# Macaron block: expert feed-forward, attention, Toeplitz token mixing and channel mixing

A Trainium2 kernel in raw Bass, and a series of changes to it. Each change is traced through the code, then its result is given.

Every engine runs the same `schedule`; `put` counts each call for its engine, emits it only on that engine's own queue, and returns a token of semaphore and count. Later instructions order themselves by waiting for such tokens, and `Slot.free` holds the tokens of a buffer's last users. The generators in `side` (such as `prep`, `project` and `values`) are advanced by `step`, so a yield only decides where in the common order a `put` falls. `Pool.take` yields while the pool is empty, whereas a `Ring` or a direct index hands out a slot at once. The phases share `X`, the 16 `qk` tiles, eight PSUM banks and the carved tile `BIG`, with `fence` refreshing `big_free` from the counts of the four compute engines.

## The inputs

The reference program's inputs, by name, type and shape:

~~~text
L0_attn_x: float32 [8, 256, 128]
L0_attn_w_q: float32 [128, 128]
L0_attn_w_k: float32 [128, 128]
L0_attn_w_v: float32 [128, 128]
L0_attn_w_o: float32 [128, 128]
L0_ffn_W_in: float32 [128, 128]
L0_ffn_in_norm_w: float32 [128]
L0_ffn_Wr: float32 [8, 128]
L0_ffn_expert_bias: float32 [8]
L0_ffn_Wg: float32 [8, 512, 128]
L0_ffn_Wu: float32 [8, 512, 128]
L0_ffn_Wd: float32 [8, 128, 512]
L0_ffn_enorm_w: float32 [8, 128]
L0_ffn_out_norm_w: float32 [128]
L0_ffn_W_out: float32 [128, 128]
L1_attn_W_uv: float32 [128, 256]
L1_attn_W_o: float32 [128, 128]
L1_attn_rpe_in_w: float32 [1, 32]
L1_attn_rpe_hid_w: float32 [3, 32, 32]
L1_attn_rpe_ln_g: float32 [3, 32]
L1_attn_rpe_ln_b: float32 [3, 32]
L1_attn_rpe_out_w: float32 [32, 128]
L1_attn_decay_gamma: float32 [128]
L1_ffn_W_r: float32 [128, 128]
L1_ffn_W_k: float32 [128, 128]
L1_ffn_W_v: float32 [128, 128]
L1_ffn_mu_r: float32 [128]
L1_ffn_mu_k: float32 [128]
~~~

## The kernel

This version passes the check below. Parts that the changes do not touch are left out, as marked.

~~~python
from contextlib import ExitStack
import numpy as np
import concourse.bass as bass
from concourse import mybir
F32 = mybir.dt.float32
F32R = mybir.dt.float32r
I32 = mybir.dt.int32
ALU = mybir.AluOpType
ACT = mybir.ActivationFunctionType
AX = mybir.AxisListType
NT = 16
NB = 8
E = 8
NF = 4
NH = 16
BIGN = 13824
EPS_LN = 1e-5
EPS_RMS = float(np.finfo(np.float32).eps)
SMALL = {
    "X": [128, NT, 128], "ident": [128, 128], "ones": [128, 32], "half": [128, 16], "lower": [128, E, E],
    "w_in": [128, 128], "w_out": [128, 128], "w_r8": [128, E], "w_o": [128, 128], "w_v": [128, 128],
    "cw_r": [128, 128], "cw_k": [128, 128], "cw_v": [128, 128], "w_uv": [128, 256], "w_o1": [128, 128],
    "cols": [128, 16], "qcols": [128, 10], "ebias": [128, E], "BIG": [128, BIGN],
}
N_DMA = 64
ENGINES = ("sync", "gpsimd", "scalar", "vector", "tensor")
def flatten(waits):
    for w in waits:
        if isinstance(w, list):
            yield from flatten(w)
        elif w is not None:
            yield w
class Queue:
    def __init__(self, engine, eng, done, landed):
        self.engine, self.eng, self.done, self.landed = engine, eng, done, landed
        self.count = {e: 0 for e in ENGINES}
        self.dmas = 0
        self.reached = {}
    def wait(self, waits):
        need = {}
        for s, v in flatten(waits):
            if v > self.reached.get(s.name, 0):
                need[s.name] = (s, max(v, need.get(s.name, (s, 0))[1]))
        for name, (s, v) in need.items():
            self.eng.wait_ge(s, v)
            self.reached[name] = v
    def put(self, engine, emit, *waits):
        self.count[engine] += 1
        if engine == self.engine:
            self.wait(waits)
            emit(self.eng).then_inc(self.done[engine], 1)
        return (self.done[engine], self.count[engine])
    def dma(self, engine, dst, src, *waits):
        s = self.landed[self.dmas]
        self.dmas += 1
        if engine == self.engine:
            self.wait(waits)
            self.eng.dma_start(dst, src).then_inc(s, 16)
        return (s, 16)
    def now(self):
        return [(self.done[e], self.count[e]) for e in ("tensor", "vector", "scalar", "gpsimd") if self.count[e]]
class Slot:
    def __init__(self, t):
        self.t = t
        self.free = []
class Ring:
    def __init__(self, slots):
        self.slots, self.n = slots, -1
    def next(self):
        self.n += 1
        return self.slots[self.n % len(self.slots)]
class Pool:
    def __init__(self, slots):
        self.slots = list(slots)
    def take(self):
        while not self.slots:
            yield
        return self.slots.pop(0)
    def give(self, slot, readers):
        slot.free = readers
        self.slots.append(slot)
def step(gens):
    for g in list(gens):
        try:
            next(g)
        except StopIteration:
            if g in gens:
                gens.remove(g)
def drain(gen):
    while True:
        try:
            next(gen)
        except StopIteration as e:
            return e.value
def macaron_kernel(nc, a):
    with ExitStack() as ctx:
        m = memory(nc, ctx)
        done = {e: ctx.enter_context(nc.semaphore("done_" + e)) for e in ENGINES}
        landed = [ctx.enter_context(nc.semaphore(f"landed{i}")) for i in range(N_DMA)]
        block = ctx.enter_context(nc.Block())
        @block.sync
        def _(eng):
            schedule(Queue("sync", eng, done, landed), a, m)
        @block.gpsimd
        def _(eng):
            schedule(Queue("gpsimd", eng, done, landed), a, m)
        @block.scalar
        def _(eng):
            schedule(Queue("scalar", eng, done, landed), a, m)
        @block.vector
        def _(eng):
            schedule(Queue("vector", eng, done, landed), a, m)
        @block.tensor
        def _(eng):
            schedule(Queue("tensor", eng, done, landed), a, m)
def memory(nc, ctx):
    m = {}
    def sb(name, shape, dt=F32):
        m[name] = ctx.enter_context(nc.sbuf_tensor(name, shape, dt))
# ... lines 120 to 129 left out
    for i in range(16):
        sb(f"qk{i}", [128, 512], F32R)
    for i in range(3):
        sb(f"st6_{i}", [128, 4, 6])
# ... lines 134 to 137 left out
    for i in range(8):
        m[f"bank{i}"] = ctx.enter_context(nc.psum_tensor(f"bank{i}", [128, 512], F32))
    return m
def schedule(Q, a, m):
# ... lines 142 to 144 left out
    cw_r, cw_k, cw_v, w_uv, w_o1 = m["cw_r"], m["cw_k"], m["cw_v"], m["w_uv"], m["w_o1"]
    cols, qcols, ebias, BIG = m["cols"], m["qcols"], m["ebias"], m["BIG"]
    XN = [Slot(m[f"XN{i}"]) for i in range(2)]
    XT = [Slot(m[f"XT{i}"]) for i in range(2)]
    WG, WU, WD = ([[m[f"{w}{p}{e}"] for e in range(E)] for p in "hl"] for w in ("WG", "WU", "WD"))
    qk = [Slot(m[f"qk{i}"]) for i in range(16)]
    bank = [Slot(m[f"bank{i}"]) for i in range(8)]
    class Carve:
        def __init__(self):
            self.at = 0
        def take(self, n):
            r = BIG[:, self.at:self.at + n]
            self.at += n
            assert self.at <= BIGN, self.at
            return r
    x_in = [load("sync", X[:, 4 * c:4 * c + 4, :], a["x"][:, 4 * c:4 * c + 4, :]) for c in range(4)]
    l_id = load("scalar", ident[:, :], a["ident"])
    l_cols = load("scalar", cols[:, :], a["cols"])
    l_in = load("scalar", w_in[:, :], a["w_in"])
    l_r8 = load("scalar", w_r8[:, :], a["w_r8"])
    l_eb = load("scalar", ebias[:, :], a["expert_bias"].partition_broadcast(128))
    l_lo = load("scalar", lower[:, :, :], a["lower"])
    stage = Ring([Slot(BIG[:, 5120 + 512 * i:5120 + 512 * (i + 1)]) for i in range(4)])
    l_out = load("scalar", w_out[:, :], a["w_out"])
    l_qc = load("scalar", qcols[:, :], a["qcols"])
    l_wo = load("scalar", w_o[:, :], a["w_o"])
    l_wv = load("scalar", w_v[:, :], a["w_v"])
# ... lines 172 to 175 left out
    l_o1 = load("scalar", w_o1[:, :], a["w_o1"])
    m_ones = put("gpsimd", lambda e: e.memset(ones[:, :], 1.0))
    m_half = put("gpsimd", lambda e: e.memset(half[:, :], -0.5))
    w_ready = []
    for e_ in range(E):
        eng = "vector" if e_ == 0 else "gpsimd"
        toks = []
        for k, W in enumerate((WG, WU, WD)):
# ... lines 184 to 187 left out
            lo = lo[:, :] if k < 2 else lo[:, :, :].rearrange("p a b -> p (a b)")
            h = put("scalar", lambda e, hi=hi, src=st.t: e.activation(hi, src, ACT.Copy), ld)
            l = put(eng, lambda e, lo=lo, hi=hi, src=st.t: e.tensor_tensor(
                lo, src, hi.bitcast(F32), ALU.subtract), ld, h)
            st.free = [l]
            toks += [h, l]
        w_ready.append(toks)
    stat = [Slot(tuple(m[f"{n}{i}"] for n in ("st6_", "st2_", "var", "rs", "jk"))) for i in range(3)]
    stats_p = Pool(stat)
    xns, xts = Pool(XN), Pool(XT)
    last_x = [[x] for x in x_in]
    def rsqrt(dst, src, mul, eps, tmp, *waits):
        t = put("gpsimd", lambda e: e.tensor_scalar(tmp, src, mul, eps, ALU.mult, ALU.add), *waits)
        w = half[:, 0:tmp.shape[1]]
        return put("gpsimd", lambda e: e.tensor_tensor(dst, tmp, w, ALU.pow), t, m_half)
    def norm_rows(c, out, lag=1):
        s = yield from stats_p.take()
        st6, st2, var, rs, _ = s.t
        toks = []
        for t in range(4):
            b = put("vector", lambda e, t=t: e.bn_stats(st6[:, t, :], X[:, 4 * c + t, :]), last_x[c], s.free)
            toks.append(put("vector", lambda e, t=t: e.bn_aggr(st2[:, t, :], st6[:, t, :]), b))
            if lag > 1:
                yield
        r = rsqrt(rs[:, 0:4], st2[:, :, 1], 1.0, EPS_LN, var[:, 0:4], toks)
        yield from rest(lag)
        done = []
        for t in range(4):
            done.append(put("vector", lambda e, t=t: e.tensor_scalar(
                out.t[:, 128 * t:128 * t + 128], X[:, 4 * c + t, :], st2[:, t, 0:1], rs[:, t:t + 1],
                ALU.subtract, ALU.mult), r, toks, out.free))
        stats_p.give(s, done)
        return done
    def turn(src, bk, *waits, n=4):
        def emit(e):
            for t in range(n):
                m = e.transpose(bk.t[:, 128 * t:128 * t + 128], src[:, 128 * t:128 * t + 128], ident[:, :])
            return m
        return put("tensor", emit, bk.free, l_id, *waits)
    def rows(bk, lhs, rhs, *waits, n=4):
        w = rhs.shape[1]
        def emit(e):
            for t in range(n):
                m = e.matmul(bk.t[:, w * t:w * t + w], lhs(t), rhs, start=True, stop=True)
            return m
        return put("tensor", emit, bk.free, *waits)
    def rest(n):
        for _ in range(n):
            yield
    def turned_norm(c, xn, xt, bk, padded=False, lag=1):
        d = yield from norm_rows(c, xn, lag)
        yield from rest(lag)
        pool = bk
        bk = yield from pool.take()
        t = turn(xn.t, bk, d)
        xn.free = [t]
        dst = xt.t[:, :, 1:257] if padded else xt.t[:, :, :].rearrange("p a b -> p (a b)")[:, 0:512]
        src = bk.t[:, :].rearrange("p (a b) -> p a b", a=2) if padded else bk.t[:, :]
        yield
        ev = put("scalar", lambda e: e.activation(dst, src, ACT.Copy), t, xt.free)
        pool.give(bk, [ev])
        yield
        return ev
    def flat(xt):
        return xt.t[:, :, :].rearrange("p a b -> p (a b)")[:, 0:512]
    def ffn():
        cv = Carve()
        hi_t, lo_t = qk[0:2], qk[2:4]
        ahr, alr = Ring(qk[4:10]), Ring(qk[10:16])
        hrow = Slot(cv.take(512))
        hT = Slot(cv.take(512))
        sg = Ring([Slot(cv.take(512)) for _ in range(2)])
        av = Ring([Slot(cv.take(512)) for _ in range(2)])
        sq = [Slot(cv.take(512)) for _ in range(4)]
        assert cv.at <= 5120
        cv.at = 7168
        ow = [Slot(cv.take(512)) for _ in range(8)]
        acc = [Slot(cv.take(512)) for _ in range(2)]
        ssr = Slot(cv.take(512))
        gw = cv.take(960)
        gb = [gw[:, 32 * i:32 * i + 32].rearrange("p (t e) -> p t e", e=E) for i in range(8)]
        gc = [gw[:, 256 + 256 * i:512 + 256 * i].rearrange("p (t e j) -> p t e j", t=4, e=E) for i in range(2)]
        gsm = gw[:, 768:784]
        gates = [Slot(gw[:, 800 + 32 * i:832 + 32 * i].rearrange("p (t e) -> p t e", e=E)) for i in range(2)]
        sarr = [Slot(gw[:, 880 + 16 * i:896 + 16 * i]) for i in range(4)]
        for s in [hrow, hT] + sg.slots + av.slots + sq + ow + acc + [ssr]:
            s.free = list(big_free)
# ... lines 275 to 278 left out
        G, U, O = Ring(bank[0:2]), Ring(bank[2:4]), Ring(bank[4:6])
        misc = Pool(bank[6:8])
        h_ready, g_ready, acc_last = {}, {}, {}
        users = {}
        def prep(c):
            xt = yield from xts.take()
            ev = yield from turned_norm(c, XN[c % 2], xt, misc, lag=2)
            yield
            z = yield from misc.take()
# ... lines 288 to 301 left out
            for t in range(4):
                done.append(put("vector", lambda e, t=t: e.tensor_scalar(
                    hrow.t[:, 128 * t:128 * t + 128], z.t[:, 128 * t:128 * t + 128], rs[:, t:t + 1], None,
                    ALU.mult), r, hrow.free))
            stats_p.give(s, done)
            misc.give(z, done)
            yield from rest(2)
            bk = yield from misc.take()
            tt = turn(hrow.t, bk, done)
            hrow.free = [tt]
            yield
            f = put("scalar", lambda e: e.activation(hT.t, bk.t[:, :], ACT.Copy, scale=cols[:, 8:9]),
                    tt, l_cols, hT.free)
            misc.give(bk, [f])
            hi, lo = hi_t[c % 2], lo_t[c % 2]
            h = put("scalar", lambda e: e.activation(hi.t[:, :], hT.t, ACT.Copy), f, hi.free)
            yield
            l = put("vector", lambda e: e.tensor_tensor(lo.t[:, :], hT.t, hi.t[:, :].bitcast(F32), ALU.subtract),
# ... lines 320 to 362 left out
        def tail(c, hf, sqt, owt):
            yield from rest(2)
            bk = yield from misc.take()
            def emit(e):
                for j in range(4):
                    m = e.matmul(bk.t[32 * j:32 * j + 32, :], ones[:, :], sq[j].t, start=True, stop=True)
                return m
# ... lines 370 to 465 left out
        def halves(c, e_, f, v_, t2):
            ah, al = ahr.next(), alr.next()
            t3 = put("scalar", lambda e: e.activation(ah.t[:, :], v_.t, ACT.Copy), t2, ah.free)
            t4 = put("vector", lambda e: e.tensor_tensor(
                al.t[:, :], v_.t, ah.t[:, :].bitcast(F32), ALU.subtract), t3, al.free)
            v_.free = [t4]
            pending.append((c, e_, f, ah, al, [t3, t4]))
        def down(item):
            c, e_, f, ah, al, at = item
            if f == 0:
                state["O"] = O.next()
            ob = state["O"]
            def emit(e):
                e.matmul(ob.t[:, :], WD[0][e_][:, f, :], ah.t[:, :], start=(f == 0), stop=False)
                e.matmul(ob.t[:, :], WD[1][e_][:, f, :], ah.t[:, :], start=False, stop=False)
                return e.matmul(ob.t[:, :], WD[0][e_][:, f, :], al.t[:, :], start=False, stop=(f == NF - 1))
            tk = put("tensor", emit, at, ob.free if f == 0 else None, w_ready[e_])
            ah.free = al.free = [tk]
            if f == NF - 1:
                j = e_ % 4
                s1 = put("scalar", lambda e: e.activation(sq[j].t, ob.t[:, :], ACT.Square), tk, sq[j].free)
                os_ = ow[e_]
                s2 = put("scalar", lambda e: e.activation(os_.t, ob.t[:, :], ACT.Copy, scale=cols[:, e_:e_ + 1]),
                         tk, os_.free, l_cols)
                ob.free = [s1, s2]
                state.setdefault((c, e_ // 4), ([], []))
                state[(c, e_ // 4)][0].append(s1)
# ... lines 493 to 495 left out
        for c in range(4):
            for e_ in range(E):
                if e_ == 0 and c < 3:
                    side.append(prep(c + 1))
                for f in range(NF):
# ... lines 501 to 503 left out
                    def three(bk, W):
                        def emit(e):
                            e.matmul(bk.t[:, :], W[0][e_][:, fs], hi.t[:, :], start=True, stop=False)
                            e.matmul(bk.t[:, :], W[1][e_][:, fs], hi.t[:, :], start=False, stop=False)
                            return e.matmul(bk.t[:, :], W[0][e_][:, fs], lo.t[:, :], start=False, stop=True)
                        return emit
                    tg = put("tensor", three(g, WG), g.free, h_ready[c], w_ready[e_])
                    tu = put("tensor", three(u, WU), u.free)
                    s_, v_ = sg.next(), av.next()
                    t1 = put("scalar", lambda e, s_=s_, g=g: e.activation(s_.t, g.t[:, :], ACT.Silu), tg, s_.free)
# ... lines 514 to 531 left out
    def attention():
        cv = Carve()
        vaug = [Slot(cv.take(2048).rearrange("p (t h k) -> p t h k", t=4, h=NH)) for _ in range(2)]
        pt = Ring([Slot(cv.take(512)) for _ in range(8)])
        nmt = cv.take(1024).rearrange("p (q g k) -> p q g k", q=2, g=4)
        nm = [Slot(nmt[:, :, g, :]) for g in range(4)]
        os_ = Ring([Slot(cv.take(512)) for _ in range(2)])
        ccs = Ring([Slot(cv.take(512)) for _ in range(2)])
        cT = Slot(cv.take(512))
        rds = Ring([Slot(cv.take(16).rearrange("p (a j) -> p a j", j=4)) for _ in range(2)])
        wq = cv.take(512).rearrange("p (g k) -> p g k", g=4)
        wk = cv.take(512).rearrange("p (g k) -> p g k", g=4)
        l_wq = load("sync", wq, a["w_q"], big_free)
        l_wk = load("sync", wk, a["w_k"], big_free)
        ones_v = [put("gpsimd", lambda e, v=v: e.memset(v.t, 1.0), big_free) for v in vaug]
        zero_n = put("gpsimd", lambda e: e.memset(nmt, 0.0), big_free)
        for s in pt.slots + nm + os_.slots + ccs.slots + rds.slots + [cT]:
            s.free = list(big_free)
        vas = Pool(vaug)
        trips = Pool([Slot([qk[5 * i + k].t for k in range(5)]) for i in range(3)])
        for s in trips.slots:
            s.free = list(big_free)
        mx, stp, ob = Ring(bank[0:2]), Ring(bank[2:4]), bank[4]
        ms = Pool(bank[5:8])
        units = 8 * NT // 4
        ready, vready, lowered = {}, {}, {}
        red, exps, joined = {}, {}, {}
        def project(c):
            xt = yield from xts.take()
            xn = yield from xns.take()
            ev = yield from turned_norm(c, xn, xt, ms, lag=2)
            xns.give(xn, xn.free)
            yield
            bk = yield from ms.take()
            used = [rows(bk, lambda t: flat(xt)[:, 128 * t:128 * t + 128], w_v[:, :], ev, l_wv)]
            yield
            va = yield from vas.take()
            src = bk.t[:, :].rearrange("p (t h k) -> p (t h) k", t=4, h=NH)
            dst = va.t.rearrange("p t h k -> p (t h) k")[:, :, 0:8]
            v = put("scalar", lambda e: e.activation(dst, src, ACT.Copy), used, va.free, ones_v)
            ms.give(bk, [v])
            vready[c] = (va, v)
            yield
            for g in range(4):
                trip = yield from trips.take()
                got = []
                for k, w, lw in ((0, wq, l_wq), (1, wk, l_wk)):
                    dst = trip.t[k]
                    bk = yield from ms.take()
                    mm = put("tensor", lambda e: e.matmul(bk.t[:, :], w[:, g, :], flat(xt), start=True, stop=True),
                             ev, lw, bk.free)
                    used.append(mm)
                    yield
                    h = put("scalar", lambda e: e.activation(
                        dst[:, :], bk.t[:, :], ACT.Identity, scale=qcols[:, 3 * k:3 * k + 1],
                        bias=qcols[:, 3 * k + 2:3 * k + 3]), mm, trip.free, l_qc)
                    yield
                    l = put("vector", lambda e: e.scalar_tensor_tensor(
                        dst[:, :], bk.t[:, :], qcols[:, 3 * k + 1:3 * k + 2], dst[:, :].bitcast(F32),
                        ALU.mult, ALU.add), h)
                    ms.give(bk, [h, l])
                    got.append(l)
                    yield
                kt, got = trip.t[1], got[:1]
                for j in (1, 2):
                    got.append(put("scalar", lambda e: e.activation(
                        trip.t[1 + j][:, :], kt[:, :].bitcast(F32), ACT.Copy, scale=qcols[:, 6 + j:7 + j]),
                        l, trip.free))
                for j in (3, 0):
                    got.append(put("gpsimd", lambda e: e.tensor_tensor(
                        trip.t[1 + j][:, :], kt[:, :].bitcast(F32),
                        qcols[:, 6 + j:7 + j].broadcast_to([128, 512]), ALU.mult), l, got[1:], trip.free))
                ready[(c, g)] = (trip, got)
                yield
            xts.give(xt, used)
        def operands(u, j):
            c, g, hb = u // 8, u % 8 // 2, u % 2
            trip, tok = ready[(c, g)]
            return trip, tok, 256 * hb, trip.t[0], trip.t[1 + j]
        def maximum(u, j):
            _, tok, base, qs, ks = operands(u, j)
            bk, n = mx.next(), nm[u % 4]
            def emit(e):
                for q in range(2):
                    mm = e.matmul(bk.t[:, 256 * q:256 * q + 256], qs[:, base + 128 * q:base + 128 * q + 128],
                                  ks[:, base:base + 256], start=True, stop=True)
                return mm
            mm = put("tensor", emit, bk.free, tok)
            x = put("vector", lambda e: e.tensor_reduce(
                n.t[:, :, 32 * j + 24], bk.t[:, :].rearrange("p (q k) -> p q k", q=2), AX.X, ALU.max,
                negate=True), mm, n.free, zero_n)
            bk.free = [x]
            red.setdefault(u, []).append(x)
        def lower_queries(u):
            _, _, base, qs, _ = operands(u, 0)
            n = nm[u % 4]
            yield from rest(2)
            bk = yield from ms.take()
            def emit(e):
                for q in range(2):
                    mm = e.transpose(bk.t[:, 128 * q:128 * q + 128], n.t[:, q, :], ident[:, :])
                return mm
            tt = put("tensor", emit, red[u], bk.free)
            n.free = [tt]
            yield
            dst = qs[:, base:base + 256]
            ad = put("vector", lambda e: e.tensor_tensor(dst, dst.bitcast(F32), bk.t[:, 0:256], ALU.add), tt)
            ms.give(bk, [ad])
            lowered[u] = ad
        def weights(u, j):
            trip, _, base, qs, ks = operands(u, j)
            bk, p = stp.next(), pt.next()
            def emit(e):
                for k in range(2):
                    mm = e.matmul(bk.t[:, 256 * k:256 * k + 256], ks[:, base + 128 * k:base + 128 * k + 128],
                                  qs[:, base:base + 256], start=True, stop=True)
                return mm
            mm = put("tensor", emit, bk.free, lowered[u])
            x = put("scalar", lambda e: e.activation(p.t, bk.t[:, :], ACT.Exp, scale=8.0 ** -0.5), mm, p.free)
            bk.free = [x]
            if u % 2 == 1 and j == 3:
                trips.give(trip, [mm])
            exps.setdefault(u, []).append((x, p))
        def values(u):
            c, g, hb = u // 8, u % 8 // 2, u % 2
            va, v_done = vready[c]
            slots = [p for _, p in exps[u]]
            yield from rest(2)
            for k in range(2):
                def emit(e):
                    for j in range(4):
                        mm = e.matmul(ob.t[32 * j:32 * j + 32, 256 * hb:256 * hb + 256],
                                      va.t[:, 2 * hb + k, 4 * g + j, :], slots[j].t[:, 256 * k:256 * k + 256],
                                      start=(k == 0), stop=(k == 1), tile_position=(0, 32 * j))
                    return mm
                pv = put("tensor", emit, [x for x, _ in exps[u]], v_done, ob.free)
                if k == 0:
                    yield
            for p in slots:
                p.free = [pv]
            if hb == 1 and g == 3:
                vas.give(va, [pv])
            if hb == 0:
                return
            yield
            o = os_.next()
            ev = put("scalar", lambda e: e.activation(o.t, ob.t[:, :], ACT.Copy), pv, o.free)
            ob.free = [ev]
            yield from rest(2)
            bk = yield from ms.take()
            tt = turn(o.t, bk, ev)
            o.free = [tt]
            yield
            T = bk.t[:, :].rearrange("p (a j k) -> p a j k", a=4, j=4)
            if g == 0:
                joined[c] = (ccs.next(), [])
            cc, cc_done = joined[c]
            rd = rds.next()
            rc = put("vector", lambda e: e.reciprocal(rd.t, T[:, :, :, 8]), tt, rd.free)
            dst = cc.t.rearrange("p (a g j k) -> p a g j k", a=4, g=4, j=4)[:, :, g, :, :]
            sc = rd.t.unsqueeze(3).broadcast_to([128, 4, 4, 8])
            new = put("vector", lambda e: e.tensor_tensor(dst, T[:, :, :, 0:8], sc, ALU.mult), rc, tt, cc.free)
            rd.free = [new]
            ms.give(bk, [rc, new])
            cc_done.append(new)
            if g < 3:
                return
            yield from rest(2)
            bk = yield from ms.take()
            tt = turn(cc.t, bk, cc_done)
            cc.free = [tt]
            yield
            ev = put("scalar", lambda e: e.activation(cT.t, bk.t[:, :], ACT.Copy), tt, cT.free)
            ms.give(bk, [ev])
            yield from rest(2)
            bk = yield from ms.take()
            p = rows(bk, lambda t: cT.t[:, 128 * t:128 * t + 128], w_o[:, :], ev, l_wo)
            cT.free = [p]
            yield
            xc = X[:, 4 * c:4 * c + 4, :].rearrange("p t d -> p (t d)")
            x = put("vector", lambda e: e.tensor_tensor(xc, xc, bk.t[:, :], ALU.add), p, last_x[c])
            ms.give(bk, [x])
            last_x[c] = [x]
        side = [project(0)]
        for u in range(units + 2):
            if u % 8 == 0 and u < units - 8:
                side.append(project(u // 8 + 1))
            while u < units and (u // 8, u % 8 // 2) not in ready:
                step(side)
            for j in range(4):
# ... lines 722 to 733 left out
    def layer():
# ... lines 735 to 738 left out
        C = cv.take(768).rearrange("p (k f d) -> p k f d", k=3, f=2)
        small = cv.take(1200)
        sets = Pool([Slot(cv.take(4096)) for _ in range(2)])
        for s in sets.slots:
            s.free = list(big_free)
        P = Pool(bank)
# ... lines 745 to 760 left out
        lidx = load("sync", idx, a["idx"], big_free)
        om = put("vector", lambda e: e.tensor_scalar(cols[:, 12:14], cols[:, 10:12], -1.0, 1.0, ALU.mult, ALU.add),
                 l_cols, big_free)
        spectrum = []
        def kernel_spectrum(bufs):
# ... lines 766 to 776 left out
            yield
            def turn_h(src, *waits):
                bk = yield from P.take()
                def emit(e):
                    for t in range(2):
                        mm = e.transpose(bk.t[0:32, 128 * t:128 * t + 128], src[:, t, :], ident[:, :])
                    return mm
                tt = put("tensor", emit, bk.free, l_id, *waits)
                yield
                ev = put("scalar", lambda e: e.activation(hT, bk.t[0:32, 0:256], ACT.Copy), tt)
                P.give(bk, [ev])
                yield
                return ev
# ... lines 790 to 825 left out
            for k in range(3):
                bk = yield from P.take()
                def emit(e):
                    for f in range(2):
                        for t in range(2):
                            src = ft if k == 0 else ct
                            col = (256 if k == 2 else 0) + 128 * f
                            mm = e.matmul(bk.t[:, 128 * f:128 * f + 128], src[:, t, col:col + 128], Tt[:, t, :],
                                          start=(t == 0), stop=(t == 1))
                    return mm
# ... lines 836 to 880 left out
        def toeplitz(c, B):
            uv = B.t[:, 0:1024].rearrange("p (t k) -> p t k", t=4)
            VF = [B.t[:, 1024 + 256 * i:1280 + 256 * i] for i in range(4)]
            PF = [B.t[:, 2048 + 256 * i:2304 + 256 * i] for i in range(4)]
            tm = [B.t[:, 3072 + 256 * i:3328 + 256 * i] for i in range(2)]
            Y = B.t[:, 3584:4096].rearrange("p (t d) -> p t d", t=4)
# ... lines 887 to 904 left out
            for f in range(2):
                bk = yield from P.take()
                def emit(e):
                    for i in range(2):
                        for t in range(2):
                            mm = e.matmul(b2(bk.t[:, 256 * i:256 * i + 256]),
                                          ft[:, t, 256 * i + 128 * f:256 * i + 128 * f + 128],
                                          uv.rearrange("p (b j) k -> p b j k", j=2)[:, :, t, 128:256],
                                          start=(t == 0), stop=(t == 1))
                    return mm
# ... lines 915 to 924 left out
            for f in range(2):
# ... lines 926 to 930 left out
                y1 = put("vector", lambda e: e.tensor_tensor(b2(PF[2 + f]), b2(im_), cb(2), ALU.mult), w, B.free)
                y2 = put("gpsimd", lambda e: e.tensor_tensor(b2(tm[1]), b2(re_), cb(1), ALU.mult), w, B.free, pr)
                yield
                x3 = put("vector", lambda e: e.tensor_tensor(PF[f], PF[f], tm[0], ALU.add), x1, x2)
# ... lines 935 to 937 left out
            bk = yield from P.take()
            def emit(e):
                for i in range(2):
                    for f in range(4):
                        mm = e.matmul(bk.t[:, 256 * i:256 * i + 256], it[:, f, 128 * i:128 * i + 128], PF[f],
                                      start=(f == 0), stop=(f == 3))
                return mm
            mm = put("tensor", emit, pr, lit, bk.free)
            yield
            ys = []
# ... lines 948 to 957 left out
            xt = yield from xts.take()
            ev = put("scalar", lambda e: e.activation(flat(xt), bk.t[:, :], ACT.Copy), tt, xt.free)
            P.give(bk, [ev])
            yield
# ... lines 962 to 971 left out
        def chain(c):
            B = yield from sets.take()
            yield from channel_mix(c, B)
            yield from toeplitz(c, B)
            yield from channel_mix(c, B)
            sets.give(B, B.free)
# ... lines 978 to 986 left out
    def fence():
        big_free[:] = Q.now()
# ... lines 989 to 996 left out
def _tables():
    n = 256
    j = np.arange(n)[:, None]
    f = np.arange(n)[None, :]
    ang = 2.0 * np.pi * ((j * f) % 512) / 512.0
    re, im = np.cos(ang), -np.sin(ang)
    alt = np.where(np.arange(n) % 2 == 0, 1.0, -1.0)
    fim = im.copy()
    fim[:, 0] = alt
    cre = re.copy()
    cre[:, 0] = alt
    c2 = -im
    c2[:, 0] = 0.0
    dft = np.concatenate([re, fim], 1)
    dft_c = np.concatenate([c2, cre], 1)
    w = np.full((n, 1), 2.0 / 512)
    w[0] = 1.0 / 512
    ire = w * re.T
    iim = (2.0 / 512) * im.T
    iim[0] = alt / 512
    idft = np.concatenate([ire, iim], 0)
    split = lambda m: np.ascontiguousarray(m.reshape(-1, 128, m.shape[1]).transpose(1, 0, 2)).astype(np.float32)
    e = np.arange(8)
    low = np.broadcast_to((e[None, :] < e[:, None]).astype(np.float32), (128, 8, 8))
    q = np.zeros((128, 10), np.float32)
    part = (np.arange(128) % 32) // 8
    q[:, 0] = np.where(part < 2, 1.0, np.where(part == 2, -1.0, 0.0))
    q[:, 1] = part == 2
    q[:, 3] = np.where((part == 0) | (part == 2), 1.0, np.where(part == 1, -1.0, 0.0))
    q[:, 4] = part == 1
    q[:, 5] = np.arange(128) % 32 == 24
    q[:, 6:10] = np.arange(128)[:, None] // 32 == np.arange(4)[None, :]
    idx = np.stack([np.arange(128), np.arange(128) + 128], 1).astype(np.float32)
    return {"dft": split(dft), "dft_c": split(dft_c), "idft": split(idft), "lower": np.ascontiguousarray(low),
            "qcols": q, "idx": idx, "ident": np.eye(128, dtype=np.float32)}
def _layout(i):
    f = np.ascontiguousarray
    tile = lambda x: f(x.reshape(16, 128, 128).transpose(1, 0, 2))
    def heads(w):
        o = np.zeros((128, 4, 4, 4, 8), w.dtype)
        o[:, :, :, 0:3, :] = w.T.reshape(128, 4, 4, 1, 8)
        return o.reshape(128, 4, 128)
    def experts(wg, wu, wd):
        o = np.zeros((128, 8, 3, 512), wg.dtype)
        o[:, :, 0] = wg.transpose(2, 0, 1)
        o[:, :, 1] = wu.transpose(2, 0, 1)
        o[:, :, 2] = wd.transpose(2, 0, 1).reshape(4, 128, 8, 128).transpose(1, 2, 0, 3).reshape(128, 8, 512)
        return o.reshape(128, 8, 1536)
    cols = np.zeros((128, 16), np.float32)
    cols[:, 0:8] = i["L0_ffn_enorm_w"].T
    cols[:, 8] = i["L0_ffn_in_norm_w"]
    cols[:, 9] = i["L0_ffn_out_norm_w"]
    cols[:, 10] = i["L1_ffn_mu_r"]
    cols[:, 11] = i["L1_ffn_mu_k"]
    return {
        "x": tile(i["L0_attn_x"]),
        "w_e": experts(i["L0_ffn_Wg"], i["L0_ffn_Wu"], i["L0_ffn_Wd"]),
        "cols": cols,
        "w_in": f(i["L0_ffn_W_in"].T), "w_out": f(i["L0_ffn_W_out"].T), "w_r8": f(i["L0_ffn_Wr"].T),
        "expert_bias": i["L0_ffn_expert_bias"],
# ... lines 1057 to 1066 left out
def kernel(**inputs):
# ... lines 1068 to 1071 left out
    for name, x in _layout({k: np.asarray(v) for k, v in inputs.items()}).items():
        x = np.ascontiguousarray(x)
        arrays[f"in_{name}_dram"] = x
        args[name] = nc.dram_tensor(f"in_{name}_dram", x.shape, mybir.dt.from_np(x.dtype), kind="ExternalInput").ap()
    args["out"] = nc.dram_tensor("out_0_dram", (128, 16, 128), F32, kind="ExternalOutput").ap()
    macaron_kernel(nc, args)
    r = _run(nc, [arrays], core_ids=[0])
    got = np.asarray(r.results[0]["out_0_dram"])
    return np.ascontiguousarray(got.transpose(1, 0, 2)).reshape(8, 256, 128)
~~~

## The check

Each version is built for the chip and then run in the instruction-level simulator with its race detector on. The run must end, and the outputs must be finite and agree with the reference within bounds. A version can fail by a data race (a PSUM bank conflict among them), a semaphore race, a deadlock, NaN or inf, wrong values, a read of memory that it has not written, or a refusal by the build. The simulator fills memory that was never written with NaN and refuses most reads of bytes that still belong to an earlier tile.

## Change 1, to the kernel above

~~~diff
--- before.py
+++ after.py
@@ -235,7 +235,7 @@
         for _ in range(n):
             yield
     def turned_norm(c, xn, xt, bk, padded=False, lag=1):
-        d = yield from norm_rows(c, xn, lag)
+        d = yield from norm_rows(c, xn)
         yield from rest(lag)
         pool = bk
         bk = yield from pool.take()
~~~

The call to `norm_rows` in `turned_norm` no longer passes `lag`, so that generator runs with its default of 1 and yields fewer times. Two things are to be checked: whether the `tensor_scalar` reads of `st2` and `rs` wait for `toks` and `r` without relying on the yields, and whether every slot and bank that `prep` and `project` reach earlier carries its latest readers in `free`.

Each `bn_aggr` waits for its `bn_stats` token `b` and adds its own token to `toks`. `rsqrt` gives `toks` to the gpsimd `tensor_scalar` that reads `st2`; the `ALU.pow` instruction waits for `t` and returns `r`. The four vector `tensor_scalar` puts carry `r, toks, out.free`. A token is a semaphore and a count fixed inside `put`, so going from six yields to one moves queue positions only, and both reads stay covered.

A put that moves earlier is harmed by a stale `free`, one that does not yet name the last readers. The `stat` tiles come from `stats_p`, banks from `misc` or `ms`, `xt` from `xts`, and in `project` also `xn` from `xns`; `take` yields until the readers have been handed in by `give`. `prep` indexes `XN[c % 2]` directly. There `xn.free = [t]` is stored in the step that queues the turn, and `prep(c + 2)` joins `side` only in chunk `c + 1`, after chunk `c` has consumed the `hi` and `lo` that `prep(c)` makes behind that turn. `hrow` and `hT` are filled further on, in the same order by every `prep`, and `step` advances the older `prep` first. Every slot reached carries its readers.

Verdict: it passes the check.

Result: the version passed the check.

## Change 2, to the kernel above

~~~diff
--- before.py
+++ after.py
@@ -20,7 +20,7 @@
     "X": [128, NT, 128], "ident": [128, 128], "ones": [128, 32], "half": [128, 16], "lower": [128, E, E],
     "w_in": [128, 128], "w_out": [128, 128], "w_r8": [128, E], "w_o": [128, 128], "w_v": [128, 128],
     "cw_r": [128, 128], "cw_k": [128, 128], "cw_v": [128, 128], "w_uv": [128, 256], "w_o1": [128, 128],
-    "cols": [128, 16], "qcols": [128, 10], "ebias": [128, E], "BIG": [128, BIGN],
+    "cols": [128, 16], "qcols": [128, 8], "ebias": [128, E], "BIG": [128, BIGN],
 }
 N_DMA = 64
 ENGINES = ("sync", "gpsimd", "scalar", "vector", "tensor")
@@ -207,10 +207,8 @@
         for t in range(4):
             b = put("vector", lambda e, t=t: e.bn_stats(st6[:, t, :], X[:, 4 * c + t, :]), last_x[c], s.free)
             toks.append(put("vector", lambda e, t=t: e.bn_aggr(st2[:, t, :], st6[:, t, :]), b))
-            if lag > 1:
-                yield
         r = rsqrt(rs[:, 0:4], st2[:, :, 1], 1.0, EPS_LN, var[:, 0:4], toks)
-        yield from rest(lag)
+        yield
         done = []
         for t in range(4):
             done.append(put("vector", lambda e, t=t: e.tensor_scalar(
@@ -548,7 +546,7 @@
         for s in pt.slots + nm + os_.slots + ccs.slots + rds.slots + [cT]:
             s.free = list(big_free)
         vas = Pool(vaug)
-        trips = Pool([Slot([qk[5 * i + k].t for k in range(5)]) for i in range(3)])
+        trips = Pool([Slot([qk[3 * i + k].t for k in range(3)]) for i in range(5)])
         for s in trips.slots:
             s.free = list(big_free)
         mx, stp, ob = Ring(bank[0:2]), Ring(bank[2:4]), bank[4]
@@ -592,29 +590,25 @@
                     ms.give(bk, [h, l])
                     got.append(l)
                     yield
-                kt, got = trip.t[1], got[:1]
-                for j in (1, 2):
-                    got.append(put("scalar", lambda e: e.activation(
-                        trip.t[1 + j][:, :], kt[:, :].bitcast(F32), ACT.Copy, scale=qcols[:, 6 + j:7 + j]),
-                        l, trip.free))
-                for j in (3, 0):
-                    got.append(put("gpsimd", lambda e: e.tensor_tensor(
-                        trip.t[1 + j][:, :], kt[:, :].bitcast(F32),
-                        qcols[:, 6 + j:7 + j].broadcast_to([128, 512]), ALU.mult), l, got[1:], trip.free))
-                ready[(c, g)] = (trip, got)
+                ke, ko = trip.t[1], trip.t[2]
+                o = put("gpsimd", lambda e: e.tensor_scalar(
+                    ko[:, :], ke[:, :].bitcast(F32), qcols[:, 7:8], None, ALU.mult), got[1], trip.free)
+                got.append(put("gpsimd", lambda e: e.tensor_scalar(
+                    ke[:, :], ke[:, :].bitcast(F32), qcols[:, 6:7], None, ALU.mult), o))
+                ready[(c, g)] = (trip, got + [o])
                 yield
             xts.give(xt, used)
         def operands(u, j):
             c, g, hb = u // 8, u % 8 // 2, u % 2
             trip, tok = ready[(c, g)]
-            return trip, tok, 256 * hb, trip.t[0], trip.t[1 + j]
+            return trip, tok, 256 * hb, slice(64 * (j // 2), 64 * (j // 2) + 64), trip.t[0], trip.t[1 + j % 2]
         def maximum(u, j):
-            _, tok, base, qs, ks = operands(u, j)
+            _, tok, base, r, qs, ks = operands(u, j)
             bk, n = mx.next(), nm[u % 4]
             def emit(e):
                 for q in range(2):
-                    mm = e.matmul(bk.t[:, 256 * q:256 * q + 256], qs[:, base + 128 * q:base + 128 * q + 128],
-                                  ks[:, base:base + 256], start=True, stop=True)
+                    mm = e.matmul(bk.t[:, 256 * q:256 * q + 256], qs[r, base + 128 * q:base + 128 * q + 128],
+                                  ks[r, base:base + 256], start=True, stop=True, tile_position=(r.start, 0))
                 return mm
             mm = put("tensor", emit, bk.free, tok)
             x = put("vector", lambda e: e.tensor_reduce(
@@ -623,7 +617,7 @@
             bk.free = [x]
             red.setdefault(u, []).append(x)
         def lower_queries(u):
-            _, _, base, qs, _ = operands(u, 0)
+            _, _, base, _, qs, _ = operands(u, 0)
             n = nm[u % 4]
             yield from rest(2)
             bk = yield from ms.take()
@@ -639,12 +633,12 @@
             ms.give(bk, [ad])
             lowered[u] = ad
         def weights(u, j):
-            trip, _, base, qs, ks = operands(u, j)
+            trip, _, base, r, qs, ks = operands(u, j)
             bk, p = stp.next(), pt.next()
             def emit(e):
                 for k in range(2):
-                    mm = e.matmul(bk.t[:, 256 * k:256 * k + 256], ks[:, base + 128 * k:base + 128 * k + 128],
-                                  qs[:, base:base + 256], start=True, stop=True)
+                    mm = e.matmul(bk.t[:, 256 * k:256 * k + 256], ks[r, base + 128 * k:base + 128 * k + 128],
+                                  qs[r, base:base + 256], start=True, stop=True, tile_position=(r.start, 0))
                 return mm
             mm = put("tensor", emit, bk.free, lowered[u])
             x = put("scalar", lambda e: e.activation(p.t, bk.t[:, :], ACT.Exp, scale=8.0 ** -0.5), mm, p.free)
@@ -1018,14 +1012,15 @@
     split = lambda m: np.ascontiguousarray(m.reshape(-1, 128, m.shape[1]).transpose(1, 0, 2)).astype(np.float32)
     e = np.arange(8)
     low = np.broadcast_to((e[None, :] < e[:, None]).astype(np.float32), (128, 8, 8))
-    q = np.zeros((128, 10), np.float32)
+    q = np.zeros((128, 8), np.float32)
     part = (np.arange(128) % 32) // 8
     q[:, 0] = np.where(part < 2, 1.0, np.where(part == 2, -1.0, 0.0))
     q[:, 1] = part == 2
     q[:, 3] = np.where((part == 0) | (part == 2), 1.0, np.where(part == 1, -1.0, 0.0))
     q[:, 4] = part == 1
     q[:, 5] = np.arange(128) % 32 == 24
-    q[:, 6:10] = np.arange(128)[:, None] // 32 == np.arange(4)[None, :]
+    q[:, 6] = np.arange(128) % 64 < 32
+    q[:, 7] = np.arange(128) % 64 >= 32
     idx = np.stack([np.arange(128), np.arange(128) + 128], 1).astype(np.float32)
     return {"dft": split(dft), "dft_c": split(dft_c), "idft": split(idft), "lower": np.ascontiguousarray(low),
             "qcols": q, "idx": idx, "ident": np.eye(128, dtype=np.float32)}
~~~

Four masked key tiles become two, `ke` and `ko`, read by 64-row matmuls, with five three-tile `trips`, a narrower `qcols` and a single yield in `norm_rows`. Two things are to be checked: whether rows `r` of the tile `operands` returns hold nonzero keys only for head `j`, and whether `ke` is masked in place only after `ko` has read it unmasked.

`heads` reserves 32 rows per head, so head `j` of a group lies in rows 32j to 32j+31. Column 6 of `qcols` is 1 on rows 0-31 and 64-95, column 7 on rows 32-63 and 96-127. `operands` returns 64 rows and `trip.t[1 + j % 2]`: `j` = 0 reads `ke` rows 0-63, nonzero in 0-31; `j` = 1 reads `ko`, nonzero in 32-63; `j` = 2 and 3 leave 64-95 and 96-127. `tile_position=(r.start, 0)` matches the operands' start rows 0 and 64, as the TensorE page of the Trainium skill requires. Only head `j` contributes.

The `ko` multiply waits for `got[1]`, the finished key tile, and `trip.free`. The in-place multiply of `ke` waits for `o`, so the unmasked keys have been read. `ready` holds both masks and the query token, and `maximum` waits for all of them.

The largest tile index is 3*4+2 = 14 of 16, and `qcols` is indexed no higher than 7. In `norm_rows` the `tensor_scalar` puts still wait for `r, toks, out.free`.

Verdict: it passes the check.

Result: the version passed the check.

## Change 3, to the kernel above

~~~diff
--- before.py
+++ after.py
@@ -592,16 +592,12 @@
                     ms.give(bk, [h, l])
                     got.append(l)
                     yield
-                kt, got = trip.t[1], got[:1]
-                for j in (1, 2):
-                    got.append(put("scalar", lambda e: e.activation(
-                        trip.t[1 + j][:, :], kt[:, :].bitcast(F32), ACT.Copy, scale=qcols[:, 6 + j:7 + j]),
-                        l, trip.free))
-                for j in (3, 0):
-                    got.append(put("gpsimd", lambda e: e.tensor_tensor(
-                        trip.t[1 + j][:, :], kt[:, :].bitcast(F32),
-                        qcols[:, 6 + j:7 + j].broadcast_to([128, 512]), ALU.mult), l, got[1:], trip.free))
-                ready[(c, g)] = (trip, got)
+                ke, ko = trip.t[1], trip.t[2]
+                o = put("gpsimd", lambda e: e.tensor_scalar(
+                    ko[:, :], ke[:, :].bitcast(F32), qcols[:, 7:8], None, ALU.mult), got[1], trip.free)
+                got.append(put("gpsimd", lambda e: e.tensor_scalar(
+                    ke[:, :], ke[:, :].bitcast(F32), qcols[:, 6:7], None, ALU.mult), o))
+                ready[(c, g)] = (trip, got + [o])
                 yield
             xts.give(xt, used)
         def operands(u, j):
~~~

The four per-group key copies in `project` are replaced by two gpsimd multiplies, which write `trip.t[2]` and then `trip.t[1]` in place. Two things are to be checked: whether `ke` is masked only after `ko` has read it, and whether each tile `trip.t[1 + j]` that `operands` returns for `j` from 0 to 3 holds the current keys of head `j`.

`got[1]` is the `scalar_tensor_tensor` that finishes `trip.t[1]`. The multiply into `ko` waits for it and for `trip.free`, and the in-place multiply of `ke` waits for `o`. The unmasked keys are therefore read before they are overwritten. With the ten-column `qcols`, column 6 keeps rows 0-31 and column 7 rows 32-63, so tiles 1 and 2 are right for `j` = 0 and 1.

`operands` still returns `trip.t[1 + j]`, which for `j` = 2 and 3 is `trip.t[3]` and `trip.t[4]`. `project` now writes `trip.t[k]` for `k` 0 and 1, then `ko` and `ke`: tiles 0 to 2 only. Tiles 3 and 4 of the three trips are `qk[3]`, `qk[4]`, `qk[8]`, `qk[9]`, `qk[13]` and `qk[14]`, which `ffn` uses as `lo_t[1]` and as slots of `ahr` and `alr`.

Those tiles hold finite feed-forward halves, already fenced through `big_free`, so no wait is missing and the reads of them meet no NaN. For two heads in four, `maximum` and `weights` multiply the queries by activations instead of keys, and the attention output is wrong.

Verdict: it gives wrong values.

Result: the version gave wrong values.

~~~text
output 0 (8, 256, 128): relative error 6.706e-01 (under 2e-2 is asked for); farthest at (7, 231, 85): 788.6317138671875 for -44.76476287841797
~~~
